# A change to a kernel

A Trainium2 kernel in raw Bass. Each change is traced through the code before it is run; then its result is given, and at the end why.

## The inputs

From the reference program:

~~~python
kernel_name = 'mk_vit_tower_d1_tok_img768_r4_bb1511'
~~~

The reference program's inputs, by name, type and shape:

~~~text
x: float32 [16, 3, 96, 96]
L0_tok_ln1_w: float32 [768]
L0_tok_ln1_b: float32 [768]
L0_tok_W: float32 [768, 192]
L0_tok_b: float32 [192]
L0_tok_ln2_w: float32 [192]
L0_tok_ln2_b: float32 [192]
L0_tok_cls: float32 [1, 192]
L0_tok_pos: float32 [37, 192]
L0_attn_gamma: float32 [192]
L0_attn_W_in: float32 [384, 192]
L0_attn_b_in: float32 [384]
L0_attn_conv_w: float32 [384, 4]
L0_attn_A: float32 [384, 16]
L0_attn_Bp: float32 [384, 16]
L0_attn_C: float32 [384, 16]
L0_attn_W_out: float32 [192, 384]
L0_attn_b_out: float32 [192]
L0_ffn_moe0_W1: float32 [192, 768]
L0_ffn_moe0_b1: float32 [768]
L0_ffn_moe0_W2: float32 [768, 192]
L0_ffn_moe0_b2: float32 [192]
L0_ffn_A1_W: float32 [5, 192, 768]
L0_ffn_A1_b: float32 [5, 768]
L0_ffn_A2_W: float32 [5, 768, 192]
L0_ffn_A2_b: float32 [5, 192]
L0_ffn_G_W: float32 [6, 192, 2]
L0_ffn_mids: int32 [64]
~~~

## The kernel

This version passes the check below. Parts that the changes do not touch are left out, as marked.

~~~python
import math
import concourse.bass as bass
from concourse import mybir
from contextlib import ExitStack
def vit_tower_kernel(nc, x, ln1_w, ln1_b, tok_W, tok_b, ln2_w, ln2_b, cls, pos,
                     gamma, W_in, b_in, conv_w, A, Bp, C, W_out, b_out,
                     m0_W1, m0_b1, m0_W2, m0_b2, A1_W, A1_b, A2_W, A2_b, G_W, out):
    F32 = mybir.dt.float32
    ALU = mybir.AluOpType
    ACT = mybir.ActivationFunctionType
    AX = mybir.AxisListType
    MUL, ADD, SUB = ALU.mult, ALU.add, ALU.subtract
    NB, NC, IMG, _ = x.shape
# ... lines 14 to 16 left out
    D = tok_W.shape[1]
    DL, DR = 128, D - 128
    S = NH * NW
    T = S + 1
    NS = NB * S
# ... lines 22 to 34 left out
    KC = NC * H2
    HH = HID // 2
    M2 = M // 2
    EPS5, EPS6 = 1e-5, 1e-6
    NBG = [3, 2, 3, 2, 3, 3]
    B0 = [0, 14, 3, 6, 8, 11]
    NG = len(NBG)
# ... lines 42 to 45 left out
    RW = 96
    ST = 4 * NW
    XC = NS - 2 * S + RW + ST
    EO = [0, 2, 1]
    C1 = -math.pi / 72
    COEF = [C1 ** n / math.factorial(n) * (-1) ** (n // 2) for n in range(1, 14, 2)]
# ... lines 52 to 56 left out
    PT = 120
    WARM, WARM2 = 10, 2
    KP = 72
    ctx = ExitStack()
    with ctx:
# ... lines 62 to 73 left out
        def sem(name):
            return ctx.enter_context(nc.semaphore(name))
        ident = sb("ident", [128, 128])
# ... lines 77 to 79 left out
        eps5 = sb("eps5", [128, 1])
        neg_half = sb("neg_half", [128, 1])
        Fk = sb("Fk", [KP, 2 * S + T])
# ... lines 83 to 86 left out
        tb_v = sb("tb_v", [128, 2, S])
        tb_n = sb("tb_n", [128, 2, S])
        tb_s = sb("tb_s", [128, 2, S])
# ... lines 90 to 92 left out
        GW = 3 * CLS + 2 + 4 * S
        G = sb("G", [PT, GW])
        gC1, gA1, gA0 = G[:, 0:CLS], G[:, CLS:2 * CLS + 1], G[:, 2 * CLS + 1:3 * CLS + 2]
        gB2, gB1 = G[:, 3 * CLS + 2:3 * CLS + 2 + 2 * S], G[:, 3 * CLS + 2 + 2 * S:GW]
# ... lines 97 to 102 left out
        xT = within(xT_area, 0, [128, KC, XC])
# ... lines 104 to 116 left out
        tokb = sb("tokb", [RW + ST, D])
        nmask = sb("nmask", [ST, NW])
        eps_rows = sb("eps_rows", [ST, 2])
        fold_rows = sb("fold_rows", [KP, D + 1])
# ... lines 121 to 136 left out
        KT = sb("KT", [KP, E])
# ... lines 138 to 151 left out
        ms1T = sb("ms1T", [KP, NS])
        st2 = sb("st2", [CLS, NG, 6])
        ag2 = sb("ag2", [CLS, NG, 2])
        ve2 = sb("ve2", [CLS, NG])
        rs2 = sb("rs2", [128, NG])
        h = sb("h", [CLS + 1, NG, D])
        h2 = sb("h2", [CLS + 1, NG, D])
        st3 = sb("st3", [CLS + 1, NG, 6])
        ag3 = sb("ag3", [CLS + 1, NG, 2])
        s3 = sb("s3", [CLS + 1, NG, 2])
        one3 = sb("one3", [CLS + 1, NG])
        nm3 = sb("nm3", [CLS + 1, NG])
        xs = sb("xs", [CLS + 1, NG, D])
        r = sb("r", [CLS + 1, NG, D])
# ... lines 166 to 174 left out
        st4 = sb("st4", [CLS + 1, NG, 6])
        ag4 = sb("ag4", [CLS + 1, NG, 2])
        ve4 = sb("ve4", [CLS + 1, NG])
        rs4 = sb("rs4", [CLS + 1, NG])
        x4TT = sb("x4TT", [128, 2, NB, T])
        xcL = sb("xcL", [128, 4, NB, 2])
        xcR = sb("xcR", [128, 4, NB, 2])
# ... lines 182 to 204 left out
        ps = ctx.enter_context(nc.psum_tensor("ps", [128, 8, 512], F32))
        h_dram = nc.dram_tensor("h_scratch", [NB, T, D], F32).ap()
        DG = S * (CLS + 1)
        ZR, ZC = 4, 84
        g_dram = nc.dram_tensor("g_scratch", [2 * S * ZR * ZC], F32).ap()
        g_half = [g_dram[3 * DG * i:3 * DG * (i + 1)] for i in range(2)]
        g_rows = [a[0:CLS * CLS].rearrange("(q c) -> q c", c=CLS) for a in g_half]
        l_ln1, l_gam, l_bin, l_ssm, l_cw, l_tokb, l_cls, l_ln2, l_pos, l_b1, l_bout, l_b2 = [sem(f"l_{n}") for n in (
# ... lines 213 to 219 stand in the diff
        s_h3, l_h3c, s_out = [sem(n) for n in ("s_h3", "l_h3c", "s_out")]
        l_h3q = [sem(f"l_h3q{q}") for q in range(NQ)]
        pool_step, ident_ready, const_ready, table_ready, posb_ready, perm_ready, co_ready, K_ready = [sem(n) for n in (
            "pool_step", "ident_ready", "const_ready", "table_ready", "posb_ready", "perm_ready", "co_ready",
# ... lines 224 to 231 stand in the diff
        h_free, h2_ready, rc_ready, xs_ready, Y_ready, u_ready, h3_ready, x4_ready = [sem(n) for n in (
            "h_free", "h2_ready", "rc_ready", "xs_ready", "Y_ready", "u_ready", "h3_ready", "x4_ready")]
        xc_ready, gmax_ready, oc_ready, o_ready, plo_ready, phi_ready = [sem(n) for n in (
            "xc_ready", "gmax_ready", "oc_ready", "o_ready", "plo_ready", "phi_ready")]
        warm_ready, x0v_ready, x0p_ready, t_xh = [sem(n) for n in ("warm_ready", "x0v_ready", "x0p_ready", "t_xh")]
        sig_ready, xr_ready, rows_ready, rs1_ready, xT_ready, wT_ready = [sem(n) for n in (
            "sig_ready", "xr_ready", "rows_ready", "rs1_ready", "xT_ready", "wT_ready")]
        rs2_ready, rs3_ready, r_ready, KT_ready, Kh_ready, bK_ready, w0_ready, ob_ready, Psb_ready = [
            sem(n) for n in ("rs2_ready", "rs3_ready", "r_ready", "KT_ready", "Kh_ready", "bK_ready",
                             "w0_ready", "ob_ready", "Psb_ready")]
        x4T_cls, x4T_half, x4T_ready, hid_ready, hlo_ready, hhi_ready, hpar_ready, hcls_ready, gexp_ready, opar_ready = [
            sem(n) for n in (
            "x4T_cls", "x4T_half",
            "x4T_ready", "hid_ready", "hlo_ready", "hhi_ready", "hpar_ready", "hcls_ready", "gexp_ready",
            "opar_ready")]
        t_X = [sem("t_X0"), sem("t_X1")]
        t_gT, t_dR = sem("t_gT"), sem("t_dR")
        t_x, t_rows, t_ms1, t_h, t_w, t_K, t_Kh, t_d, t_ob, t_P, t_O, t_x4 = [sem(f"t_{n}") for n in (
            "x", "rows", "ms1", "h", "w", "K", "Kh", "d", "ob", "P", "O", "x4")]
        t_g, t_uplo, t_uphi, t_tlo, t_thi, t_dnpar, t_dncls, t_oc, t_up, t_dn = [sem(f"t_{n}") for n in (
# ... lines 252 to 272 left out
            return ps[:, b:b + 2, :].rearrange("p k (s c) -> p (k s) c", s=2)[:, 0:3]
        def width(g):
            return 2 * ROWS[g] + (1 if g == 0 else 0)
        def mcols(g):
            c0 = width(g - 1) if g % 2 else 0
            return slice(c0, c0 + width(g))
# ... lines 279 to 286 stand in the diff
        block = ctx.enter_context(nc.Block())
        @block.sync
        def _(sp):
            def load_x(c, hh):
                sp.dma_start(x_sb[:, c, HB * IMG * hh:HB * IMG * (hh + 1)],
                             x[:, c].rearrange("b (n h q) w -> h b n (q w)", n=NH, h=H2)[hh]).then_inc(l_x[c][hh], 16)
# ... lines 293 to 301 left out
            load_W(0, 1)
            load_x(1, 1)
            load_W(1, 1)
            load_x(2, 0)
            load_x(2, 1)
            sp.dma_start(Win_sb[:, :, 0:D], W_in.rearrange("(p e) d -> p e d", e=ET)).then_inc(l_Win, 16)
# ... lines 308 to 314 stand in the diff
            sp.dma_start(posb[0:CLS, :], pos[1:T].unsqueeze(0).broadcast_to([3, S, D])).then_inc(l_pos, 16)
            sp.dma_start(posb[CLS:CLS + 1, :], pos[0:1]).then_inc(l_pos, 16)
            sp.dma_start(h[CLS:CLS + 1, 0, :], cls).then_inc(l_cls, 16)
            sp.dma_start(WoutL[:, :], W_out[0:DL]).then_inc(l_Wout, 16)
            sp.dma_start(WoutR[:, :], W_out[D - 128:D]).then_inc(l_Wout, 16)
            sp.wait_ge(const_ready, 5)
            sp.dma_start(g_dram.rearrange("(p a c) -> p a c", a=ZR, c=ZC),
                         Fz[:, 0:ZC].unsqueeze(1).broadcast_to([2 * S, ZR, ZC])).then_inc(s_gz, 16)
# ... lines 323 to 331 left out
            for i in range(2):
                sp.dma_start(g_half[i].rearrange("(b r) -> b r", b=3)[:, 0:S * CLS]
                             .rearrange("b (f c) -> f b c", c=CLS)[:, :, 0:S],
                             gT[S * i:S * (i + 1), :].unsqueeze(1).broadcast_to([S, 3, S])).then_inc(s_gd, 16)
# ... lines 336 to 338 left out
            sp.wait_ge(Gz_ready, 1)
# ... lines 340 to 353 left out
            sp.dma_start(A2bc[:, :], A2_b[0:NLO].unsqueeze(1).broadcast_to([NLO, 2 * NB, D])).then_inc(l_A2b, 16)
            sp.dma_start(A2bp[:, :], A2_b[NLO:NEXP].unsqueeze(0).broadcast_to([NLO * NB, NHI, D])).then_inc(l_A2b, 16)
# ... lines 356 to 368 left out
            sp.dma_start(h_dram[:, 0, :].unsqueeze(0), h3[CLS:CLS + 1, 0, :].unsqueeze(1).broadcast_to([1, NB, D])
# ... lines 370 to 375 left out
            sp.wait_ge(t_h, NG)
# ... lines 377 to 397 left out
        def _(pool):
            g_ = nc.gpsimd
            n_step = [0]
            def step(ins):
                n_step[0] += 1
                ins.then_inc(pool_step, 1)
                return n_step[0]
            k = step(g_.memset(ident[:, :], 0.0))
# ... lines 406 to 416 left out
            g_.affine_select(out=ident[:, :], in_=ident[:, :], compare_op=ALU.not_equal, fill=1.0,
                             base=0, pattern=[[-1, 128]], channel_multiplier=1).then_inc(ident_ready, 1)
# ... lines 419 to 424 left out
            g_.memset(eps5[:, :], EPS5).then_inc(const_ready, 1)
# ... lines 426 to 435 left out
            pool.wait_ge(const_ready, 5)
            g_.affine_select(out=nmask[:, :], in_=nmask[:, :], compare_op=ALU.is_ge, fill=0.0,
                             base=3, pattern=[[4, NW]], channel_multiplier=-1).then_inc(mask_ready, 1)
            def line_up(i):
                c, hh = chunks[i]
                pool.wait_ge(l_x[c][hh], 16)
# ... lines 442 to 457 stand in the diff
            k = step(g_.tensor_tensor(powr[:, 0, :], ssm[:, 1].rearrange("p e n -> p (e n)"),
                                      ssm[:, 2].rearrange("p e n -> p (e n)"), MUL))
            pool.wait_ge(pool_step, k)
            k = step(g_.tensor_tensor(powr[:, 1, :], powr[:, 0, :], sA, MUL))
            base, cur, i = sA, 2, 0
            while cur < T:
# ... lines 464 to 467 left out
                for c0 in range(0, n, 8):
                    c1 = min(c0 + 8, n)
                    ins = g_.tensor_tensor(powr[:, cur + c0:cur + c1, :], powr[:, c0:c1, :],
                                           base.unsqueeze(1).broadcast_to([128, c1 - c0, ET * NST]), MUL)
# ... lines 472 to 479 left out
            g_.tensor_tensor(posb[0:CLS, :], posb[0:CLS, :], ln2b_bc[:, :], ADD).then_inc(posb_ready, 1)
            pw4 = powr.rearrange("p k (e n) -> p k e n", e=ET)
            n = NST
            while n > 1:
# ... lines 484 to 486 left out
                k = step(g_.tensor_tensor(dst, pw4[:, :, :, 0:n], pw4[:, :, :, n:2 * n], ADD))
            pool.wait_ge(l_cw, 16)
            pool.wait_ge(pool_step, k)
            for j in range(DC):
                dst = Kk[:, :, :] if j == 0 else ktmp[:, j, j:T, :]
                k = step(g_.tensor_tensor(dst, Gk[:, 0:T - j, :],
                                          cw[:, :, DC - 1 - j].unsqueeze(1).broadcast_to([128, T - j, ET]), MUL))
            for j in range(1, DC):
                pool.wait_ge(pool_step, k)
                ins = g_.tensor_tensor(Kk[:, j:T, :], Kk[:, j:T, :], ktmp[:, j, j:T, :], ADD)
# ... lines 497 to 500 left out
            def residual_scales(g):
# ... lines 502 to 504 left out
                g_.tensor_scalar(one3[0:n, g:g + 1], s3[0:n, g, 0:1], 1.0, 1.0, MUL, ADD).then_inc(co_ready, 1)
                pool.wait_ge(pool_step, k)
                g_.tensor_tensor(nm3[0:n, g:g + 1], nm3[0:n, g:g + 1], s3[0:n, g, 0:1], MUL).then_inc(co_ready, 1)
            def add_ob(g):
                n = FULL[g]
                pool.wait_ge(r_ready, g + 1)
                if g == 0:
                    pool.wait_ge(ob_ready, 1)
                    pool.wait_ge(l_bout, 16)
                    k = step(g_.tensor_tensor(ob[:, :], ob[:, :], bout_bc[:, :], ADD))
                    pool.wait_ge(pool_step, k)
                g_.tensor_tensor(r[0:n, g, :], r[0:n, g, :], ob[0:n, :], ADD).then_inc(rob_ready, 1)
            def root4(g):
                n = FULL[g]
                pool.wait_ge(var4, g + 1)
                k = step(g_.tensor_scalar(ve4[0:n, g:g + 1], ag4[0:n, g, 1:2], EPS5, 1.0, ADD, MUL))
                pool.wait_ge(pool_step, k)
                g_.tensor_tensor(rs4[0:n, g:g + 1], ve4[0:n, g:g + 1], neg_half[0:n, :], ALU.pow).then_inc(rs4_ready, 1)
            def root2(g):
                n = ROWS[g]
                pool.wait_ge(var2, g + 1)
                g_.tensor_tensor(rs2[0:n, g:g + 1], ve2[0:n, g:g + 1], neg_half[0:n, :], ALU.pow
                                 ).then_inc(rs2p_ready, 1)
            def add_cls():
                pool.wait_ge(w0_ready, 1)
                k = step(g_.tensor_tensor(u1[:, :, 0], Kk[:, :, 0], w0[:, 0:1].broadcast_to([128, T]), MUL))
                k = step(g_.tensor_tensor(u1[:, :, 1:3], Kk[:, :, 2:0:-1],
                                          w0[:, 1:3].unsqueeze(1).broadcast_to([128, T, 2]), MUL))
                pool.wait_ge(pool_step, k)
                pool.wait_ge(bK_ready, 3)
                g_.tensor_tensor(u_rep[:, :, 0:CLS].rearrange("p e (b t) -> p e b t", b=3),
# ... lines 536 to 541 stand in the diff
            residual_scales(1)
            g_.memset(hid_par[:, :, :, CT // 2:], 0.0).then_inc(pads_ready, 1)
            for j in range(2):
                g_.tensor_scalar(perm[:, :, :, j],
                                 ident[:, 64 * j:64 * j + CT // 2].rearrange("p (i b) -> p i b", b=NB),
                                 1.0, 1.0, MUL, MUL).then_inc(perm_ready, 1)
            residual_scales(2)
# ... lines 549 to 556 left out
            for g in range(2, NG):
# ... lines 558 to 561 left out
            for g in range(NG):
                b1 = B0[g] + NBG[g]
                pool.wait_ge(x4T_ready, g + 1)
                g_.tensor_scalar(xcR[:, 0:3, B0[g]:b1], x4TT[:, 1, B0[g]:b1, 0:NCLS]
                                 .rearrange("p b (i j) -> p i b j", j=2), 1.0, 1.0, MUL, MUL).then_inc(xRc_ready, 1)
            pool.wait_ge(l_b2, 16)
            for q in range(NQ):
                pool.wait_ge(l_h3q[q], 16)
                g_.tensor_tensor(h3q[:, q, :], h3q[:, q, :], m0b2_bc[0:QR, :], ADD).then_inc(hq_ready, 1)
        @block.scalar
        def _(act):
            a_ = nc.scalar
            def copy(dst, src, **kw):
                return a_.activation(dst, src, ACT.Identity, **kw)
            act.dma_start(ln1_rows[0:H2, :], ln1_w.rearrange("(h q) -> h q", h=H2)).then_inc(l_ln1, 16)
            act.dma_start(ln1_rows[H2:2 * H2, :], ln1_b.rearrange("(h q) -> h q", h=H2)).then_inc(l_ln1, 16)
            for i, v in enumerate((A, Bp, C)):
                act.dma_start(ssm[:, i].rearrange("p e n -> p (e n)"), v.rearrange("(p e) n -> p (e n)", e=ET)
# ... lines 580 to 585 stand in the diff
                copy(xr[:, i].rearrange("p n (y w) -> p n y w", y=HB),
                     x_pix[:, c, hh * HB:(hh + 1) * HB].rearrange("p y n w -> p n y w")).then_inc(xr_ready, 1)
            def put_xT(i):
                c, hh = chunks[i]
                b0 = 2 * (i % 2)
                act.wait_ge(t_x, i + 1)
                copy(xT[:, i, 0:NS].rearrange("p (q g n) -> p g q n", g=2, n=3),
                     ps[:, b0:b0 + 2, 0:3 * BH].rearrange("p g (q n) -> p g q n", n=3),
                     scale=ln1_col[:, 0, hh, c:c + 1]).then_inc(xT_ready, 1)
            act.wait_ge(ln1_ready, 1)
            act.wait_ge(t_xh, 1)
            copy(xT[:, 0, 0:NS].rearrange("p (q n) -> p q n", n=NW)[:, :, 0:3],
                 ps[:, 0, 0:3 * BH].rearrange("p (q n) -> p q n", n=3),
                 scale=ln1_col[:, 0, 0, 0:1]).then_inc(xT_ready, 1)
# ... lines 600 to 608 left out
            copy(gT[:, :], ps[0:2 * S, 6, 0:S]).then_inc(gT_ready, 1)
# ... lines 610 to 616 left out
            a_.activation(ms1[:, :, 2], ms1[:, :, 1], ACT.Sqrt, bias=eps5[0:BH, :]).then_inc(rs1_ready, 1)
            act.wait_ge(F_ready, 4)
            F6 = F[0:2 * S, 0:6 * S].rearrange("p (s c) -> p s c", s=2)
            copy(F2.rearrange("p (s c) -> p s c", s=2), F6[:, :, 0:2 * S]).then_inc(Fc_ready, 1)
            act.wait_ge(const_ready, 4)
            copy(Fk[0:T, 0:2 * S].rearrange("p (s f) -> p s f", s=2), F6[0:T, :, 0:S]).then_inc(Fc_ready, 1)
# ... lines 623 to 626 left out
            def roots3(g):
                n = FULL[g]
                act.wait_ge(var3, g + 1)
                a_.activation(s3[0:n, g, 0:1], ag3[0:n, g, 1:2], ACT.Sqrt, bias=eps5[0:n, :]).then_inc(rs3_ready, 1)
                a_.activation(s3[0:n, g, 1:2], ag3[0:n, g, 1:2], ACT.Sqrt).then_inc(rs3_ready, 1)
            def put_r(g):
                n = FULL[g]
                act.wait_ge(co_ready, 2 * (g + 1))
                copy(r[0:n, g, :], h2[0:n, g, :], bias=nm3[0:n, g:g + 1], scale=one3[0:n, g:g + 1]
                     ).then_inc(r_ready, 1)
            def put_dM(p):
# ... lines 638 to 642 left out
                copy(dM[:, 0:n], ps[:, 0, 0:n]).then_inc(dM_ready, 1)
            def put_dR(p):
                act.wait_ge(t_dR, p + 1)
                copy(dR[:, 0:width(2 * p)], rbank(p)[:, 0:width(2 * p)]).then_inc(dR_ready, 1)
            def put_P(g):
# ... lines 648 to 651 left out
                copy(Psb[g % 2][0:rows, 0:nt], ps[0:rows, 5 + g % 2, 0:nt * D].rearrange("p (s d) -> p s d", s=nt)
                     ).then_inc(Psb_ready, 1)
# ... lines 654 to 658 left out
            copy(WinT[:, :], ps[:, 6, 0:E], scale=gcol[:, 0:1]).then_inc(wT_ready, 1)
            act.wait_ge(t_w, 2)
            copy(WinR[:, :], ps[:, 6, 0:E], scale=gcol[:, 1:2]).then_inc(wT_ready, 1)
            roots3(1)
            act.wait_ge(t_w, 3)
            copy(WoutT[:, 2, :], ps[:, 3, 0:D]).then_inc(wT_ready, 1)
            act.wait_ge(t_K, 1)
            copy(KT[0:T, :], ps[0:T, 6, 0:E]).then_inc(KT_ready, 1)
# ... lines 667 to 671 left out
            copy(kr[:, :, :], kh[:, :, 0:S], scale=1.0 / S).then_inc(Kh_ready, 1)
            K2b = K2.rearrange("p e s (b f) -> p e s b f", f=S)
            for s in range(2):
                copy(K2b[:, :, s], kh[:, :, S:2 * S].unsqueeze(2).broadcast_to([128, 3, 3, S]),
                     scale=(1.0 if s else -1.0) / S).then_inc(Kh_ready, 1)
            roots3(3)
            act.wait_ge(l_bin, 16)
            for i, e in enumerate(EO):
                copy(bK[:, i, :], kh[:, i, 2 * S:], scale=bin_col[:, e:e + 1]).then_inc(bK_ready, 1)
            act.wait_ge(t_w, 4)
            copy(WoutT[:, 0:2, :], ps[:, 5, 0:2 * D].rearrange("p (e d) -> p e d", e=2)).then_inc(wT_ready, 1)
# ... lines 683 to 691 left out
            copy(ob[:, :], ps[0:CLS + 1, 5, D:2 * D]).then_inc(ob_ready, 1)
            put_r(2)
            put_dM(2)
            put_dR(2)
            act.wait_ge(rc_ready, NG)
            a_.activation(table_row[:, 2:3], ones[:, 0:1], ACT.Gelu)
            put_r(3)
            put_r(4)
            put_P(2)
# ... lines 701 to 707 stand in the diff
                for to, of, s in parts:
                    if g == 0:
                        copy(x4TT[to, s, :, 0], src[of, s, CLS:CLS + 1].broadcast_to([128 if s == 0 else DR, NB])
                             ).then_inc(x4T_cls, 1)
                    ins = copy(x4TT[to, s, B0[g]:B0[g] + NBG[g], 1:T],
                               src[of, s, 0:ROWS[g]].rearrange("p (b t) -> p b t", t=S))
                    if to.start == DR:
                        ins.then_inc(x4T_ready, 1)
# ... lines 716 to 738 left out
            act.wait_ge(pads_ready, 4)
            for q in range(2):
                act.wait_ge(t_tlo, q + 1)
                copy(hid_par[:, M2 * q:M2 * (q + 1), :, 0:CT // 2],
                     ps[:, 6 + q, 0:M2 * CT].rearrange("p (m c j) -> p m j c", m=M2, j=2)).then_inc(hpar_ready, 1)
            for q in range(2):
                act.wait_ge(t_thi, q + 1)
                copy(hid_cls[:, M2 * q:M2 * (q + 1)].rearrange("p m (c j) -> p m j c", j=2),
# ... lines 747 to 751 left out
            copy(o_par[:, :], ps[:, 6, 0:D]).then_inc(opar_ready, 1)
        @block.vector
        def _(dve):
            v = nc.vector
            n_step = [0]
            def step(ins):
                n_step[0] += 1
                ins.then_inc(vec_step, 1)
                return n_step[0]
# ... lines 761 to 766 stand in the diff
            k = step(v.tensor_reduce(tcol[:, :], pt[:, :], AX.X, ADD))
            dve.wait_ge(vec_step, k)
            v.tensor_scalar(tb_v[:, 0], vf[:, :], tcol[:, 0:1], None, MUL).then_inc(vec_step, 1)
            n_step[0] += 1
            k = step(v.tensor_scalar(tb_v[:, 1], vf[:, :], tcol[:, 0:1], -float(S), MUL, ADD))
            dve.wait_ge(vec_step, k)
            k = step(v.tensor_scalar(tb_n[:, :, :], tb_v[:, :, :], 1.0 / (4 * S), MAGIC, MUL, ADD))
            dve.wait_ge(vec_step, k)
            k = step(v.tensor_scalar(tb_n[:, :, :], tb_n[:, :, :], MAGIC, 4.0 * S, SUB, MUL))
            dve.wait_ge(vec_step, k)
            k = step(v.tensor_tensor(tb_v[:, :, :], tb_v[:, :, :], tb_n[:, :, :], SUB))
            dve.wait_ge(vec_step, k)
            k = step(v.scalar_tensor_tensor(tb_v[:, :, :], tb_v[:, :, :], -1.0, tb_v[:, :, :], MUL, ALU.max))
            dve.wait_ge(vec_step, k)
# ... lines 781 to 791 stand in the diff
                            1.0, None, MUL).then_inc(x0v_ready, 1)
            dve.wait_ge(t_ln1, 1)
# ... lines 794 to 814 stand in the diff
                                blk[:, b:b + 1].unsqueeze(2).broadcast_to([128, 2, S]), MUL).then_inc(F_ready, 1)
            v.tensor_scalar(F[:, FC - 1:FC], ident[:, CLS:CLS + 1], 1.0, None, MUL).then_inc(F_ready, 1)
            for c in range(2):
                for hh in range(H2):
# ... lines 819 to 836 stand in the diff
                    k = step(v.bn_stats(st1[:, nw, 2 + hh, :], x_pix[:, 2, HB * hh:HB * (hh + 1), nw, :]))
            dve.wait_ge(vec_step, k)
# ... lines 839 to 851 stand in the diff
                                nmask[:, :].unsqueeze(1).broadcast_to([ST, q1 - q0, NW]), MUL).then_inc(ms1Tv_ready, 1)
            def center(g):
                n = ROWS[g]
                dve.wait_ge(t_h, 2 * (g // 2) + 2)
                k = step(v.bn_stats(st2[0:n, g, :], hbank(g)[:, 0:D]))
                dve.wait_ge(vec_step, k)
                k = step(v.bn_aggr(ag2[0:n, g, :], st2[0:n, g, :]))
                dve.wait_ge(vec_step, k)
                v.tensor_tensor(ve2[0:n, g:g + 1], hbank(g)[:, D:D + 1], ag2[0:n, g, 1:2], ADD).then_inc(var2, 1)
# ... lines 861 to 866 left out
            def tokens(g):
# ... lines 868 to 872 left out
                else:
                    dve.wait_ge(rs2p_ready, g - 1)
                if g == 0:
                    dve.wait_ge(posb_ready, 1)
                    dve.wait_ge(l_cls, 16)
                    dve.wait_ge(pads_ready, 3)
                dve.wait_ge(h_free, g + 1)
                v.scalar_tensor_tensor(h2[0:n, g, :], h[0:n, g, :], rs2[0:n, g:g + 1], posb[0:n, :], MUL, ADD
                                       ).then_inc(h2_ready, 1)
            def spread(g):
                n = FULL[g]
                dve.wait_ge(h2_ready, g + 1)
                k = step(v.bn_stats(st3[0:n, g, :], h2[0:n, g, :]))
                dve.wait_ge(vec_step, k)
                v.bn_aggr(ag3[0:n, g, :], st3[0:n, g, :]).then_inc(var3, 1)
            def normed(g):
                n = FULL[g]
                dve.wait_ge(rs3_ready, 2 * (g + 1))
                k = step(v.scalar_tensor_tensor(s3[0:n, g, 1:2], s3[0:n, g, 0:1], EPS6, s3[0:n, g, 1:2], MUL, ADD))
                dve.wait_ge(vec_step, k)
                v.reciprocal(s3[0:n, g, :], s3[0:n, g, :]).then_inc(rc_ready, 1)
                dve.wait_ge(rc_ready, g + 1)
# ... lines 895 to 901 stand in the diff
                if g == 0:
                    dve.wait_ge(Kh_ready, 3)
                    dve.wait_ge(t_h, NG)
                    v.tensor_scalar(w0[:, :], xbank(0)[:, :, FC - 1], 1.0, None, MUL).then_inc(w0_ready, 1)
                ya, yb = YA[:, :, 0:2 * n], YB[:, :, 0:2 * n]
                if g >= 1:
                    dve.wait_ge(Y_ready, g)
# ... lines 909 to 914 stand in the diff
                dve.wait_ge(vec_step, k)
                if g >= 4:
                    dve.wait_ge(t_P, 2)
                v.tensor_tensor(Y[g // 2 % 2][:, :, ycols(g)], ya, yb, ADD).then_inc(Y_ready, 1)
            def class_columns(g):
                b1 = B0[g] + NBG[g]
                dve.wait_ge(x4T_ready, g + 1)
                v.tensor_scalar(xcL[:, 0:3, B0[g]:b1], x4TT[:, 0, B0[g]:b1, 0:NCLS]
                                .rearrange("p b (i j) -> p i b j", j=2), 1.0, None, MUL).then_inc(xc_ready, 1)
            def norm4(g):
# ... lines 925 to 927 left out
                v.tensor_tensor(h3[0:n, g, :], oslot(g), r[0:n, g, :], ADD).then_inc(h3_ready, 1)
# ... lines 929 to 938 left out
            center(0)
            take(0)
            center(1)
            tokens(0)
            spread(0)
            take(1)
            tokens(1)
            normed(0)
            spread(1)
            center(2)
            take(2)
            normed(1)
            center(3)
            tokens(2)
            spread(2)
# ... lines 954 to 964 stand in the diff
            spread(4)
            take(5)
# ... lines 967 to 974 stand in the diff
            apply4(0)
            apply4(1)
            multiply(4)
            multiply(5)
            norm4(2)
            norm4(3)
# ... lines 981 to 986 left out
            step(v.tensor_reduce(cmask.rearrange("p (i j) -> p i j", j=2),
                                 ident[0:CT, 0:CT].rearrange("p (i b j) -> p i j b", b=NB, j=2), AX.X, ADD))
            for g in range(NG):
# ... lines 990 to 992 left out
            k = step(v.tensor_tensor(gsel[:, :, :], ps[0:CT, 0, 0:2 * NCLS]
                                     .rearrange("p (i j) -> p i j", j=2),
                                     cmask[:, :].unsqueeze(2).broadcast_to([CT, NCLS, 2]), MUL))
            dve.wait_ge(vec_step, k)
            k = step(v.tensor_reduce(lg[:, :], gsel[:, :, :].rearrange("p i j -> p j i"), AX.X, ADD))
            dve.wait_ge(vec_step, k)
            k = step(v.tensor_reduce(g_mx[:, :], lg[:, :], AX.X, ALU.max))
            dve.wait_ge(vec_step, k)
            v.tensor_scalar(g_d[:, :], lg[:, :], g_mx[:, 0:1], None, SUB).then_inc(gmax_ready, 1)
            def finish(q):
                dve.wait_ge(t_dn, q + 1)
                dve.wait_ge(hq_ready, q + 1)
                v.tensor_tensor(o[:, q, :], ps[0:QR, DN_BANK[q], 0:D], h3q[:, q, :], ADD).then_inc(o_ready, 1)
# ... lines 1006 to 1008 left out
            v.tensor_tensor(hid_lo.rearrange("p (k f) -> p k f", k=2), ps[0:CT, 6:8, 0:HH],
                            A1b_lo.rearrange("p (k f) -> p k f", k=2), ADD).then_inc(plo_ready, 1)
            dve.wait_ge(t_uphi, 1)
            for k in range(2):
                v.tensor_tensor(hid_hi[:, HH * k:HH * (k + 1)], ps[:, 3 + k, 0:HH], A1b_hi[:, HH * k:HH * (k + 1)], ADD
                                ).then_inc(phi_ready, 1)
            dve.wait_ge(gexp_ready, 1)
            k = step(v.tensor_reduce(g_s[:, :], g_e[:, :], AX.X, ADD))
# ... lines 1017 to 1021 left out
            k = step(v.tensor_reduce(g_mx[:, :], g_p[:, :], AX.X, ALU.min))
# ... lines 1023 to 1027 left out
            k = step(v.tensor_reduce(g_s[:, :], g_p[:, :], AX.X, ADD))
# ... lines 1029 to 1038 left out
            k = step(v.scalar_tensor_tensor(h3c[:, :], A2bc[:, :], gate[:, 1:2], h3c[:, :], MUL, ADD))
            dve.wait_ge(vec_step, k)
            k = step(v.scalar_tensor_tensor(h3c[:, :], A2bp[:, :], gate[:, 0:1], h3c[:, :], MUL, ADD))
# ... lines 1042 to 1044 left out
            k = step(v.scalar_tensor_tensor(oc1, ps[0:CT, 7, 0:D], gate[:, 1:2], h3c[:, :], MUL, ADD))
            dve.wait_ge(vec_step, k)
            dve.wait_ge(t_oc, 1)
            v.scalar_tensor_tensor(oc, ps[0:CT, 0, 0:D], gate[:, 0:1], oc1, MUL, ADD).then_inc(oc_ready, 1)
            finish(3)
        @block.tensor
        def _(pe):
# ... lines 1052 to 1059 left out
            pe.wait_ge(ident_ready, 1)
            pe.wait_ge(l_ln1, 32)
            for c in range(NC):
                ins = t.transpose(ps[:, 7, 2 * H2 * c:2 * H2 * (c + 1)],
                                  ln1_rows.rearrange("p (q c) -> p c q", c=NC)[:, c], ident[0:2 * H2, 0:2 * H2])
            ins.then_inc(t_ln1, 1)
            def turn(i):
# ... lines 1067 to 1072 left out
                if i == 2:
                    pe.wait_ge(xTv_ready, 1)
                for nw in range(NW):
# ... lines 1076 to 1079 left out
                    ins = t.transpose(out_, xr[:, i, nw, :], ident[0:BH, 0:BH])
                ins.then_inc(t_x, 1)
            def product(i, gs):
# ... lines 1083 to 1085 left out
                if i == 0:
                    pe.wait_ge(xTv_ready, 1)
                for g in gs:
                    if g == 1:
                        pe.wait_ge(cols_ready, 3)
                    out_ = hbank(g)[:, 0:D] if g != 1 else ps[0:RW + ST, 4, D + 1:2 * D + 1]
                    ins = mm(out_, xT[:, i, xcols(g)], W_sb[:, hh, c, :], i == 0 and g % 2 == 0, False)
                    if g == 1 and i == KC - 1:
                        ins.then_inc(t_rows, 1)
            def fold(gs):
                for g in gs:
                    mm(hbank(g), ms1T[:, cols(g)], fold_rows[:, :], False, True).then_inc(t_h, 1)
            def turn_Win():
                pe.wait_ge(l_Win, 32)
                pe.wait_ge(gT_ready, 1)
                for e in range(ET):
                    ins = t.transpose(ps[:, 6, e * 128:(e + 1) * 128], Win_sb[:, e, 0:DL], ident[:, :])
                ins.then_inc(t_w, 1)
            def turn_Win_rest():
                pe.wait_ge(wT_ready, 1)
                for e in range(ET):
                    ins = t.transpose(ps[:, 6, e * 128:(e + 1) * 128], Win_sb[:, e, DL:], ident[:, :])
                ins.then_inc(t_w, 1)
            def turn_Wout(e, bank, c0):
                L, R = [a.rearrange("p (q e) -> p e q", e=ET)[:, e] for a in (WoutL, WoutR)]
                t.transpose(ps[:, bank, c0 + D - 128:c0 + D], R, ident[:, :])
                return t.transpose(ps[:, bank, c0:c0 + DL], L, ident[:, :])
# ... lines 1113 to 1117 left out
            pe.wait_ge(tab_ready, 1)
            t.transpose(ps[0:2 * S, 6, 0:128], tb_n.rearrange("p s f -> p (s f)"), ident[:, :]).then_inc(t_gT, 1)
# ... lines 1120 to 1132 left out
            t.transpose(ps[0:ST, 0, 0:BH], ms1.rearrange("p n k -> p (n k)"), ident[0:BH, 0:BH]).then_inc(t_ms1, 1)
            product(2, [2, 3])
            pe.wait_ge(rows_ready, 1)
            pe.wait_ge(ms1Tv_ready, 2)
# ... lines 1137 to 1140 left out
            pe.wait_ge(ms1Tv_ready, 3)
# ... lines 1142 to 1151 left out
            def transform(g):
                pe.wait_ge(xs_ready, g + 1)
                if g == 0:
                    pe.wait_ge(xT_ready, 6)
                    pe.wait_ge(ms1Tv_ready, 3)
                    pe.wait_ge(F_ready, 4)
                elif g == 1:
# ... lines 1159 to 1164 left out
            def transform_rest(p):
                if p == 0:
                    pe.wait_ge(wT_ready, 3)
                elif p == 1:
                    pe.wait_ge(bK_ready, 3)
                else:
                    pe.wait_ge(Psb_ready, 2)
# ... lines 1172 to 1177 left out
            def project_in(g):
                X, L, k = xbank(g), dM[:, mcols(g)], g % 2
                w = width(g)
                mm(X[:, 0, 0:w], WinT[:, 0:128], L, k == 0, k == 1)
                mm(X[:, 1, 0:w], WinT[:, 256:384], L, False, k == 1)
                ins = mm(X[:, 2, 0:w], WinT[:, 128:256], L, k == 0, k == 1)
# ... lines 1184 to 1209 left out
            def project_out(g):
                pe.wait_ge(Y_ready, g + 1)
                if g >= 2:
                    pe.wait_ge(Psb_ready, g - 1)
                if g == 0:
                    pe.wait_ge(h_free, 4)
                    pe.wait_ge(wT_ready, 4)
                if g == 1:
# ... lines 1218 to 1225 stand in the diff
                                 WoutT[:, e, :], i == 0, i == ET - 1)
                ins.then_inc(t_P, 1)
            def invert(g):
                out_ = oslot(g)
                P0, P1 = Psb
                pe.wait_ge(Psb_ready, 2 * (g // 2) + 2 if g < 4 else g + 1)
                if g == 0:
                    pe.wait_ge(h_free, 6)
                    pe.wait_ge(l_Gt, 16 * 7)
                elif g < NG - 1:
                    pe.wait_ge(h3_ready, g)
                else:
                    pe.wait_ge(Y_ready, NG)
                R, RA = FULL[g], 2 * CLS - PT
                if g >= 4:
                    mm(out_, gA0[0:CLS, 0:R], Psb[g % 2][0:CLS, 0], True, False)
                    ins = mm(out_, gC1[0:CLS, 0:R], Psb[g % 2][0:CLS, 1], False, True)
                elif g % 2 == 0:
                    mm(out_, gA0[:, 0:R], P0[:, 0], True, False)
                    ins = mm(out_, gA1[0:RA, 0:R], P1[0:RA, 0], False, True)
                else:
                    mm(out_, gB1[:, 0:R], P1[:, 0], True, False)
                    ins = mm(out_, gB2[:, 0:R], P1[:, 1], False, True)
                ins.then_inc(t_O, 1)
            def turn_x4(g):
                n = FULL[g]
# ... lines 1252 to 1263 stand in the diff
            pe.wait_ge(K_ready, 1)
            pe.wait_ge(wT_ready, 2)
            for e in range(ET):
                ins = t.transpose(ps[0:T, 6, e * 128:(e + 1) * 128], Kk[:, :, e], ident[:, :])
            ins.then_inc(t_K, 1)
            transform(1)
# ... lines 1270 to 1290 left out
            pe.wait_ge(Psb_ready, 1)
            for i, e in enumerate(EO):
                ins = mm(ps[0:CLS + 1, 5, D:2 * D], u_rep[:, i, :], WoutT[:, e, :], i == 0, i == ET - 1)
            ins.then_inc(t_ob, 1)
            invert(0)
            transform(5)
# ... lines 1297 to 1305 stand in the diff
            invert(2)
            project_out(4)
            invert(3)
            project_out(5)
            turn_x4(2)
            invert(4)
            invert(5)
            turn_x4(3)
            def up(s, js):
                for j in js:
                    u, m = STEPS[s][j]
                    b0, nb = UPB[u]
                    pe.wait_ge(x4T_ready, (4, 6)[u])
                    mm(upslot(s, j), W1_sb[:, m * 128:(m + 1) * 128], x4TT[:, 0, b0:b0 + nb, NCLS:T], j < 2, False)
            def up_first():
                for b0, nb, n in ((B0[0], NBG[0] + NBG[2], 3), (B0[3], NBG[3], 4)):
                    pe.wait_ge(x4T_ready, n)
# ... lines 1323 to 1341 left out
            c_main, c_rest = [a.rearrange("p i b j -> p (i b j)") for a in (xcL, xcR)]
            p_main, p_rest = [a.rearrange("p i b j -> p j (i b)") for a in (xcL, xcR)]
# ... lines 1344 to 1348 left out
            pe.wait_ge(h3_ready, NG)
# ... lines 1350 to 1355 left out
            pe.wait_ge(Psb_ready, NG)
            down(0)
            pe.wait_ge(l_G, 32)
            pe.wait_ge(xc_ready, NG)
            pe.wait_ge(h3_ready, NG)
            mm(ps[0:CT, 0, 0:2 * NCLS], c_main[:, 0:CT], GL.rearrange("p i j -> p (i j)"),
               True, False)
            pe.wait_ge(xRc_ready, NG)
# ... lines 1364 to 1367 left out
            pe.wait_ge(Psb_ready, NG)
            pe.wait_ge(pads_ready, 4)
# ... lines 1370 to 1390 left out
            for m in range(M):
                ins = t.transpose(ps[:, 6 + m // M2, (m % M2) * CT:(m % M2 + 1) * CT], hid_lo[:, m * 128:(m + 1) * 128],
                                  ident[0:CT, 0:CT])
# ... lines 1394 to 1396 left out
            for m in range(M):
                ins = t.transpose(ps[:, 3 + m // M2, (m % M2) * 128:(m % M2 + 1) * 128],
                                  hid_hi[:, m * 128:(m + 1) * 128], ident[:, :])
# ... lines 1400 to 1441 left out
~~~

## The check

Each version is built for the chip and then run in the instruction-level simulator with its race detector on. The run must end, and the outputs must be finite and agree with the reference within bounds. A version can fail by a data race, a semaphore race, a deadlock, NaN or inf, wrong values, a read of memory that it has not written, or a refusal by the build. The simulator fills memory that was never written with NaN and refuses most reads of bytes that still belong to an earlier tile.

## Change 1, to the kernel above

~~~diff
--- before.py
+++ after.py
@@ -213,7 +213,7 @@
             "ln1", "gam", "bin", "ssm", "cw", "tokb", "cls", "ln2", "pos", "b1", "bout", "b2")]
         l_x = [[sem(f"l_x{c}{hh}") for hh in range(H2)] for c in range(NC)]
         l_tokW = [[sem(f"l_tokW{hh}{k}") for k in range(2)] for hh in range(H2)]
-        t_ln1, ln1_ready, pool_zero = sem("t_ln1"), sem("ln1_ready"), sem("pool_zero")
+        t_ln1, ln1_ready, pads0, rows0 = sem("t_ln1"), sem("ln1_ready"), sem("pads0"), sem("rows0")
         l_Win, l_Wout, l_G, l_A1, l_A1b, l_A2, l_A2b, l_W1, l_W2 = [sem(f"l_{n}") for n in (
             "Win", "Wout", "G", "A1", "A1b", "A2", "A2b", "W1", "W2")]
         s_gz, s_gd, l_Gt = [sem(n) for n in ("s_gz", "s_gd", "l_Gt")]
@@ -224,8 +224,8 @@
             "K_ready")]
         rob_ready, rs4_ready, xRc_ready, hq_ready, xrp_ready = [sem(n) for n in (
             "rob_ready", "rs4_ready", "xRc_ready", "hq_ready", "xrp_ready")]
-        xTv_ready, ms1Tv_ready, rs2p_ready, tab_ready, mask_ready, ms1z_ready, Gz_ready = [sem(n) for n in (
-            "xTv_ready", "ms1Tv_ready", "rs2p_ready", "tab_ready", "mask_ready", "ms1z_ready", "Gz_ready")]
+        xTv_ready, ms1Tv_ready, rs2p_ready, tab_ready, mask_ready, Gz_ready = [sem(n) for n in (
+            "xTv_ready", "ms1Tv_ready", "rs2p_ready", "tab_ready", "mask_ready", "Gz_ready")]
         gT_ready, Fc_ready, dM_ready, dR_ready = [sem(n) for n in ("gT_ready", "Fc_ready", "dM_ready", "dR_ready")]
         vec_step, pads_ready, F_ready, cols_ready, var1, var2, var3, var4 = [sem(n) for n in (
             "vec_step", "pads_ready", "F_ready", "cols_ready", "var1", "var2", "var3", "var4")]
@@ -279,8 +279,8 @@
         def rbank(p):
             return ps[:, 6 if p else 3, :]
         def x4bank(g):
-            if g == 1:
-                return ps[:, 5, 256:512].rearrange("p (s c) -> p s c", s=2)
+            if g < 2:
+                return ps[:, 0, 256 * g:256 * (g + 1)].rearrange("p (s c) -> p s c", s=2)
             return ps[:, 6 if g == NG - 1 else 0, :].rearrange("p (s c) -> p s c", s=2)
         def oslot(g):
             return ps[0:FULL[g], 7, (g % 2) * D:(g % 2 + 1) * D] if g < NG - 1 else ps[0:FULL[g], 4, 0:D]
@@ -308,7 +308,7 @@
             sp.dma_start(Win_sb[:, :, D:], W_in[:, DL:D].rearrange("(p e) d -> p e d", e=ET)).then_inc(l_Win, 16)
             sp.dma_start(cw.rearrange("p e n -> p (e n)"), conv_w.rearrange("(p e) n -> p (e n)", e=ET)
                          ).then_inc(l_cw, 16)
-            sp.wait_ge(pool_zero, 1)
+            sp.wait_ge(pads0, 1)
             sp.dma_start(tokb[RW + 2:RW + ST:4, :], tok_b.partition_broadcast(NW)).then_inc(l_tokb, 16)
             sp.dma_start(ln2w_bc[:, :], ln2_w.partition_broadcast(CLS)).then_inc(l_ln2, 16)
             sp.dma_start(ln2b_bc[:, :], ln2_b.partition_broadcast(CLS)).then_inc(l_ln2, 16)
@@ -442,16 +442,10 @@
                 g_.tensor_scalar(xr[:, i].rearrange("p n (y w) -> p n y w", y=HB),
                                  x_pix[:, c, hh * HB:(hh + 1) * HB].rearrange("p y n w -> p n y w"),
                                  1.0, 1.0, MUL, MUL).then_inc(xrp_ready, 1)
-            g_.memset(tokb[RW:RW + ST, :], 0.0).then_inc(pool_zero, 1)
-            pool.wait_ge(pool_zero, 1)
-            g_.memset(xT[:, :, NS:], 0.0).then_inc(pool_zero, 1)
             pool.wait_ge(l_x[0][0], 16)
             g_.tensor_scalar(xr[:, 0, 3:].rearrange("p n (y w) -> p n y w", y=HB),
                              x_pix[:, 0, 0:HB].rearrange("p y n w -> p n y w")[:, 3:],
                              1.0, 1.0, MUL, MUL).then_inc(x0p_ready, 1)
-            g_.memset(fold_rows[:, :], 0.0).then_inc(pool_zero, 1)
-            g_.memset(ms1T[:, :], 0.0).then_inc(ms1z_ready, 1)
-            g_.memset(G[:, :], 0.0).then_inc(Gz_ready, 1)
             line_up(1)
             pool.wait_ge(sig_ready, 1)
             sA = ssm[:, 0].rearrange("p e n -> p (e n)")
@@ -536,6 +530,7 @@
                                  u1[:, 1:T, :].rearrange("p t e -> p e t").unsqueeze(2).broadcast_to([128, 3, 3, S]),
                                  bK[:, :, 1:T].unsqueeze(2).broadcast_to([128, 3, 3, S]), ADD).then_inc(u_ready, 1)
                 g_.tensor_tensor(u_rep[:, :, CLS], u1[:, 0, :], bK[:, :, 0], ADD).then_inc(u_ready, 1)
+            g_.memset(G[:, :], 0.0).then_inc(Gz_ready, 1)
             root2(2)
             residual_scales(0)
             root2(3)
@@ -580,6 +575,8 @@
                               ).then_inc(l_ssm, 16)
             act.wait_ge(const_ready, 3)
             a_.activation(table_row[:, 0:1], ones[:, 0:1], ACT.Sigmoid)
+            copy(fold_rows[:, :], eps5[0:KP, 0:1].broadcast_to([KP, D + 1]), scale=0.0).then_inc(rows0, 1)
+            copy(ms1T[:, :], eps5[0:KP, 0:1].broadcast_to([KP, NS]), scale=0.0).then_inc(rows0, 1)
             def line_up(i):
                 c, hh = chunks[i]
                 act.wait_ge(l_x[c][hh], 16)
@@ -701,7 +698,7 @@
             put_r(5)
             put_P(3)
             def put_x4T(g):
-                act.wait_ge(t_x4, g + 1)
+                act.wait_ge(t_x4, max(g + 1, 2))
                 src = x4bank(g)
                 parts = [(slice(0, 128), slice(0, 128), 0), (slice(0, DR), slice(0, DR), 1),
                          (slice(DR, 128), slice(0, DR), 1)]
@@ -761,6 +758,8 @@
             v.memset(warm_sb[:, :], 1.0).then_inc(warm_ready, 1)
             v.memset(rs2[96:128, 0:1], 1.0).then_inc(pads_ready, 1)
             v.memset(ms1[:, :, 3], 1.0).then_inc(cols_ready, 1)
+            v.memset(tokb[RW:RW + ST, :], 0.0).then_inc(pads0, 1)
+            v.memset(xT[:, :, NS:], 0.0).then_inc(pads0, 1)
             dve.wait_ge(table_ready, 3)
             k = step(v.tensor_tensor(pt[:, :], pt[:, :], blk[:, :], MUL))
             dve.wait_ge(vec_step, k)
@@ -781,11 +780,6 @@
             k = step(v.tensor_scalar(tb_v[:, :, :], tb_v[:, :, :], float(S), None, SUB))
             dve.wait_ge(vec_step, k)
             k = step(v.tensor_tensor(tb_s[:, :, :], tb_v[:, :, :], tb_v[:, :, :], MUL))
-            dve.wait_ge(vec_step, k)
-            k = step(v.tensor_scalar(tb_n[:, :, :], tb_s[:, :, :], COEF[6], None, MUL))
-            for c in COEF[5:3:-1]:
-                dve.wait_ge(vec_step, k)
-                k = step(v.scalar_tensor_tensor(tb_n[:, :, :], tb_n[:, :, :], c, tb_s[:, :, :], ADD, MUL))
             dve.wait_ge(l_x[0][0], 16)
             v.tensor_scalar(xr[:, 0, 0:3].rearrange("p n (y w) -> p n y w", y=HB),
                             x_pix[:, 0, 0:HB].rearrange("p y n w -> p n y w")[:, 0:3],
@@ -794,21 +788,26 @@
             v.tensor_scalar(ln1_col.rearrange("p i h c -> p c i h"),
                             ps[:, 7, 0:NC * 2 * H2].rearrange("p (c i h) -> p c i h", c=NC, i=2),
                             1.0, None, MUL).then_inc(ln1_ready, 1)
-            for c in COEF[3:0:-1]:
+            dve.wait_ge(vec_step, k)
+            k = step(v.tensor_scalar(tb_n[:, :, :], tb_s[:, :, :], COEF[6], None, MUL))
+            for c in COEF[5:2:-1]:
                 dve.wait_ge(vec_step, k)
                 k = step(v.scalar_tensor_tensor(tb_n[:, :, :], tb_n[:, :, :], c, tb_s[:, :, :], ADD, MUL))
-            dve.wait_ge(vec_step, k)
-            v.scalar_tensor_tensor(tb_n[:, :, :], tb_n[:, :, :], COEF[0], tb_v[:, :, :], ADD, MUL).then_inc(tab_ready, 1)
             dve.wait_ge(ln1_ready, 1)
             dve.wait_ge(t_x, 1)
             v.tensor_scalar(xT[:, 0, 0:NS].rearrange("p (q n) -> p q n", n=NW)[:, :, 3:6],
                             ps[:, 1, 0:3 * BH].rearrange("p (q n) -> p q n", n=3),
                             ln1_col[:, 0, 0, 0:1], None, MUL).then_inc(xTv_ready, 1)
-            dve.wait_ge(pool_zero, 2)
+            dve.wait_ge(pads0, 2)
             for i in range(2):
                 v.tensor_scalar(xT[:, :, XC - ST:].rearrange("p (c h) (n k) -> p c h n k", h=H2, k=4)[:, :, :, :, 2 * i],
                                 ln1_col[:, i].rearrange("p h c -> p c h").unsqueeze(3).broadcast_to([128, NC, H2, NW]),
                                 1.0 if i else -1.0, None, MUL).then_inc(cols_ready, 1)
+            for c in COEF[2:0:-1]:
+                dve.wait_ge(vec_step, k)
+                k = step(v.scalar_tensor_tensor(tb_n[:, :, :], tb_n[:, :, :], c, tb_s[:, :, :], ADD, MUL))
+            dve.wait_ge(vec_step, k)
+            v.scalar_tensor_tensor(tb_n[:, :, :], tb_n[:, :, :], COEF[0], tb_v[:, :, :], ADD, MUL).then_inc(tab_ready, 1)
             dve.wait_ge(tab_ready, 1)
             for b in range(3):
                 v.tensor_tensor(F[:, 0:6 * S].rearrange("p (s b f) -> p s b f", s=2, b=3)[:, :, b], tb_n[:, :, :],
@@ -819,18 +818,6 @@
                     dve.wait_ge(l_x[c][hh], 16)
                 for nw in range(NW):
                     step(v.bn_stats(st1[:, nw, c, :], x_pix[:, c, :, nw, :]))
-            dve.wait_ge(ident_ready, 1)
-            step(v.tensor_reduce(eps_rows[:, 0:1], ident[0:ST, 1:ST:4], AX.X, ADD))
-            k = step(v.tensor_reduce(eps_rows[:, 1:2], ident[0:ST, 3:ST:4], AX.X, ADD))
-            dve.wait_ge(vec_step, k)
-            k = step(v.tensor_scalar(eps_rows[:, 1:2], eps_rows[:, 1:2], EPS5, None, MUL))
-            dve.wait_ge(vec_step, k)
-            k = step(v.tensor_tensor(eps_rows[:, 0:1], eps_rows[:, 0:1], eps_rows[:, 1:2], ADD))
-            dve.wait_ge(vec_step, k)
-            dve.wait_ge(pool_zero, 3)
-            step(v.tensor_scalar(fold_rows[0:ST, D:D + 1], eps_rows[:, 0:1], EPS5, None, MUL))
-            v.memset(xcR[:, 3], 0.0).then_inc(pads_ready, 1)
-            v.memset(xcL[:, 3], 0.0).then_inc(pads_ready, 1)
             for hh in range(H2):
                 dve.wait_ge(l_x[2][hh], 16)
                 for nw in range(NW):
@@ -839,13 +826,24 @@
             for nw in range(NW):
                 ins = v.bn_aggr(ms1[:, nw, 0:2], st1[:, nw].rearrange("p c s -> p (c s)"))
             ins.then_inc(var1, 1)
+            dve.wait_ge(ident_ready, 1)
+            step(v.tensor_reduce(eps_rows[:, 0:1], ident[0:ST, 1:ST:4], AX.X, ADD))
+            k = step(v.tensor_reduce(eps_rows[:, 1:2], ident[0:ST, 3:ST:4], AX.X, ADD))
+            dve.wait_ge(vec_step, k)
+            k = step(v.tensor_scalar(eps_rows[:, 1:2], eps_rows[:, 1:2], EPS5, None, MUL))
+            dve.wait_ge(vec_step, k)
+            k = step(v.tensor_tensor(eps_rows[:, 0:1], eps_rows[:, 0:1], eps_rows[:, 1:2], ADD))
+            dve.wait_ge(vec_step, k)
+            dve.wait_ge(rows0, 2)
+            step(v.tensor_scalar(fold_rows[0:ST, D:D + 1], eps_rows[:, 0:1], EPS5, None, MUL))
+            v.memset(xcR[:, 3], 0.0).then_inc(pads_ready, 1)
+            v.memset(xcL[:, 3], 0.0).then_inc(pads_ready, 1)
             dve.wait_ge(t_rows, 1)
             dve.wait_ge(l_tokb, 16)
             v.tensor_tensor(fold_rows[0:ST, 0:D], ps[RW:RW + ST, 4, D + 1:2 * D + 1], tokb[RW:RW + ST, :], ADD
                             ).then_inc(rows_ready, 1)
             dve.wait_ge(t_ms1, 1)
             dve.wait_ge(mask_ready, 1)
-            dve.wait_ge(ms1z_ready, 1)
             for q0, q1 in ((0, 3 * NH), (BH - 2 * NH, BH), (3 * NH, BH - 2 * NH)):
                 v.tensor_tensor(ms1T[0:ST, NW * q0:NW * q1].rearrange("p (q n) -> p q n", n=NW),
                                 ps[0:ST, 0, q0:q1].unsqueeze(2).broadcast_to([ST, q1 - q0, NW]),
@@ -895,7 +893,7 @@
                 dve.wait_ge(var3, g + 1)
                 v.tensor_scalar(xs[0:n, g, 0:D], h2[0:n, g, :], ag3[0:n, g, 0:1], s3[0:n, g, 1:2], SUB, MUL
                                 ).then_inc(xs_ready, 1)
-            def multiply(g):
+            def multiply(g, between=None):
                 n = ROWS[g]
                 X = xbank(g)[:, :, 0:2 * n]
                 dve.wait_ge(t_X[g % 2], 3 * (g // 2 + 1))
@@ -909,6 +907,8 @@
                 step(v.tensor_tensor(ya.rearrange("p e (q f) -> p e q f", f=S),
                                      X.rearrange("p e (q f) -> p e q f", f=S),
                                      kr[:, :, :].unsqueeze(2).broadcast_to([128, 3, 2 * NBG[g], S]), MUL))
+                if between is not None:
+                    normed(between)
                 k = step(v.tensor_tensor(yb.rearrange("p e (s c) -> p e s c", s=2),
                                          X.rearrange("p e (s c) -> p e s c", s=2)[:, :, ::-1],
                                          K2[:, :, :, 0:n], MUL))
@@ -954,11 +954,11 @@
             take(3)
             tokens(3)
             normed(2)
+            spread(3)
+            center(4)
+            normed(3)
             multiply(0)
-            spread(3)
-            normed(3)
             multiply(1)
-            center(4)
             take(4)
             center(5)
             tokens(4)
@@ -967,8 +967,7 @@
             tokens(5)
             normed(4)
             spread(5)
-            normed(5)
-            multiply(2)
+            multiply(2, between=5)
             multiply(3)
             norm4(0)
             norm4(1)
@@ -1218,8 +1217,6 @@
                     pe.wait_ge(dR_ready, 2)
                 if g == 3:
                     pe.wait_ge(dR_ready, 3)
-                if g == 4:
-                    pe.wait_ge(x4T_ready, 2)
                 for j, (pair, c0, n) in enumerate(PTILES[g]):
                     for i, e in enumerate(EO):
                         ins = mm(ps[0:n, 5 + g % 2, j * D:(j + 1) * D], Y[pair % 2][:, i, c0:c0 + n],
@@ -1252,12 +1249,10 @@
                 pe.wait_ge(x4_ready, g + 1)
                 if g == 0:
                     pe.wait_ge(dM_ready, 3)
-                elif g == 1:
-                    pe.wait_ge(Psb_ready, 3)
-                elif g < NG - 1:
+                elif g == NG - 1:
+                    pe.wait_ge(Psb_ready, NG)
+                elif g > 1:
                     pe.wait_ge(x4T_ready, g)
-                else:
-                    pe.wait_ge(Psb_ready, NG)
                 t.transpose(x4bank(g)[:, 0, 0:n], x4[0:n, g, 0:DL], ident[0:n, 0:n])
                 t.transpose(x4bank(g)[0:DR, 1, 0:n], x4[0:n, g, DL:D], ident[0:n, 0:n]).then_inc(t_x4, 1)
             transform(0)
@@ -1297,9 +1292,9 @@
             transform_rest(2)
             pe.wait_ge(ob_ready, 1)
             project_out(2)
-            invert(1)
             project_in_even(2)
             project_in_odd(2)
+            invert(1)
             project_out(3)
             turn_x4(0)
             turn_x4(1)
~~~

### Trace

**Step 1. The diff, hunk by hunk.**
- Semaphores: `pool_zero` and `ms1z_ready` go; `pads0` and `rows0` come.
- `x4bank`: groups 0 and 1 become the two 256-column halves of bank 0; bank 5 is no longer used.
- SP: the `tokb` DMA waits `pads0` 1.
- Pool: five memsets leave the front; the `G` memset returns before `root2(2)`.
- ACT: `fold_rows` and `ms1T` are zeroed by `copy(..., scale=0.0)`, `rows0` +1 each.
- `put_x4T`: waits `max(g + 1, 2)`.
- DVE: memsets of `tokb` and `xT` tails; polynomial on `tb_n` split differently; the `eps_rows` block moves after `var1`; the `ms1z_ready` wait goes.
- `multiply(g, between)`; `spread(3)`, `center(4)`, `normed(3)` move ahead of `multiply(0)`; `normed(5)` moves inside `multiply(2)`.
- PE: `project_out(4)` loses `x4T_ready` 2; `turn_x4` waits change; `invert(1)` moves behind `project_in_odd(2)`.

**Step 2. `pads0`.** Can a wait for 1 be met by the wrong increment? Both come from DVE, `tokb` first, then `xT`. The Trainium skill's PSUM page calls the VectorE queue strict FIFO, so 1 means `tokb`. SP then writes rows 98, 102, ... of `tokb`, after the memset. DVE itself waits `pads0` 2 before writing the ±1 columns of `xT`. Partition start 96 with 24 rows stays inside one quadrant.

**Step 3. The ACT zeros.** `copy` is Identity with immediate scale 0, so 0·1e-5 + 0 = 0, provided `eps5` is written. ACT stands behind `const_ready` 3. Is `eps5` among the first three increments? Lines 419 to 424 are left out, so the ordinal is not printed. The later `ACT.Sqrt, bias=eps5[0:BH, :]` precedes ACT's own wait for `const_ready` 4, which fits an ordinal of at most three but does not prove it, since lines 610 to 616 are hidden.
Readers: DVE waits `rows0` 2 before writing `fold_rows[0:ST, D:D + 1]`, and writes `ms1T` later in the same stream. PE's fold comes behind `rows_ready` and `ms1Tv_ready`, both incremented after that wait. The dropped `ms1z_ready` is thereby covered.

**Step 4. `eps_rows` moved.** The waits on `k` between its steps move with it. `pads_ready` order: rs2 pad 1, `xcR` 2, `xcL` 3, Pool's `hid_par` 4. Could Pool's arrive early and satisfy the DVE wait for 3 in `tokens(0)`? That wait is on DVE behind its own three, and Pool's memset follows `residual_scales(1)`, later than `normed(0)`. The wait for 4 on ACT and PE needs all.

**Step 5. The polynomial.** Old order of coefficients: 6; 5, 4; 3, 2, 1; 0. New: 6; `COEF[5:2:-1]` = 5, 4, 3; `COEF[2:0:-1]` = 2, 1; 0. Same values. The first read of `tb_s` is behind `dve.wait_ge(vec_step, k)` with k still that of the `tb_s` product, since the two copies between do not call `step`. Each later pass waits too.
DVE now waits `t_x` 1 before it raises `tab_ready`. Could PE wait `tab_ready` before `turn(0)`? PE's `tab_ready` wait stands at line 1118, with 1113 to 1117 left out. Those lines decide whether `turn(0)` comes first; nothing printed shows the opposite. `cols_ready` 3, which `product(0, ...)` may need for g = 1, is now raised before `tab_ready`, so that edge only loosens.

**Step 6. `G` later on Pool.** SP stops at `Gz_ready` 1. Pool ahead of the memset needs `l_x`, `l_ln2`, `l_pos`, `l_cw`, which SP issues earlier; `l_ssm` is ACT's. The printed Pool waits ahead of it name nothing SP issues afterwards. `invert(0)` still reads `G` behind `l_Gt` 112.

**Step 7. Bank 0 shared by x4 groups 0 and 1.** KP = 72 matches 2·S with S = 36, so FULL[0] = 109, inside the 128-column slots; the class column 108 fits. `turn_x4(0)` waits `dM_ready` 3, so the last transform result is out of bank 0. `turn_x4(1)` writes columns 256 and up with no new wait: transposes on one queue complete in order and nothing accumulates there. Could ACT read half 0 while PE writes half 1? That would be a bank collision; `act.wait_ge(t_x4, max(g + 1, 2))` closes it. `turn_x4(2)` rewrites bank 0 behind `x4T_ready` 2, after both reads. `project_out(4)` on bank 5 keeps `Psb_ready` 3, and no x4 data is there now.
Deadlock? `put_x4T(0)` now needs `apply4(1)`: DVE `norm4(1)`, Pool `root4(1)`, PE `invert(1)`. ACT has issued `put_P(3)` by then, and PE runs `turn_x4(1)` straight after `turn_x4(0)`. No circle.

**Step 8. `normed(5)` inside `multiply(2)`.** `transform(5)` on PE waits `xs_ready` 6, now raised only after DVE passes `t_X[0]` ≥ 6. Is `project_in` of pair 1 issued before `transform(5)`? From `invert(0)` the printed order is `transform(5)`, `transform_rest(2)`, `project_out(2)`; the last needs `multiply(2)`. So pair 1 must already stand before line 1290. `rs3_ready` 12 needs `spread(5)`, ahead on DVE. ACT's `rc_ready` 6 wait comes after `put_dR(2)`, whose input this frees. Inside, `normed` has its own local k; the outer k is taken at `yb`, later than the `ya` step, so the sum sees both.

**Step 9. `normed(3)` and `center(4)` ahead of `multiply(0)`.** `roots3(3)` follows ACT's Kh copies; `multiply(0)` itself waits `Kh_ready` 3, so those copies never depended on it. `roots3(3)` needs `spread(3)`, now earlier. `center(4)` waits `t_h` 6, so no fold writes its bank; `invert(0)` waits `h_free` 6, released by a take after it. Whether the last folds precede `transform(3)` sits in hidden lines; `transform(0)` already waits `xT_ready` 6 and `ms1Tv_ready` 3, inputs of the products and of the folds.

**Step 10. `invert(1)` later.** Before, its `pe.wait_ge(h3_ready, g)` with g = 1 came before `project_in_even(2)`, and implied DVE was past `multiply(3)`. Now PE reaches `project_in_odd(2)` with the printed waits showing only `Y_ready` 3, from `project_out(2)`. If the X banks of group 5 are those of group 3, a write may meet `multiply(3)`'s read. A `Y_ready` 4 wait would have to stand in `project_in_even` or `project_in_odd`, in lines 1184 to 1209, which are left out, as is the start of `xbank`. No printed line shows the conflict or its absence. `invert(1)` itself keeps the bank 7 guard, and `put_P(3)` needs `project_out(3)`, still behind it, so `Psb[1]` is not overwritten early. `invert(1)` waits on `norm4(0)`, reached without any pair 2 product, so no deadlock.

**Step 11. Weighing.** Nothing printed fails. The possible faults, in order of weight, are a race at `project_in_odd(2)`, a stall at `tab_ready`, and an early read of `eps5`, each resting on hidden lines. The riskiest new printed access, two x4 groups in bank 0, is closed by `act.wait_ge(t_x4, max(g + 1, 2))`. The forecast is a pass.

Verdict before the run: it passes the check (chance of passing: 68 in 100).

### Result

The version passed the check. It also gave the right result on a Trainium2 chip.

## Why change 1 passed

A near version deadlocked:

~~~text
DeadlockException: Deadlock detected!
simulate(): machine quiescent with 30 timeline(s) still parked — deadlock:
  core 0 I-1288: parked on SemWait { wait: SyncWait { sync_type: semaphore, id: 208, ant_name: Some("Psb_ready"), wait_mode: sem_ge_imm, wait_value: Some(6), wait_reg: None }, receive_overhead_ns: 29 }
  core 0 I-133: parked on SemWait { wait: SyncWait { sync_type: semaphore, id: 182, ant_name: Some("h3_ready"), wait_mode: sem_ge_imm, wait_value: Some(3), wait_reg: None }, receive_overhead_ns: 0 }
[cut]
~~~

From that version to this one:

~~~diff
--- before.py
+++ after.py
@@ -1250,8 +1250,8 @@
                 if g == 0:
                     pe.wait_ge(dM_ready, 3)
-                elif 2 <= g < NG - 1:
+                elif g == NG - 1:
+                    pe.wait_ge(Psb_ready, NG)
+                elif g > 1:
                     pe.wait_ge(x4T_ready, g)
-                else:
-                    pe.wait_ge(Psb_ready, NG)
                 t.transpose(x4bank(g)[:, 0, 0:n], x4[0:n, g, 0:DL], ident[0:n, 0:n])
                 t.transpose(x4bank(g)[0:DR, 1, 0:n], x4[0:n, g, DL:D], ident[0:n, 0:n]).then_inc(t_x4, 1)
~~~

The place that could most easily have broken is the branch choice in `turn_x4` for g = 1. Here the chain has only `elif g == NG - 1:` and `elif g > 1:` and no bare `else`, so group 1 meets neither and waits only for `x4_ready` 2. Earlier reads of bank 0 are covered by `dM_ready` 3 in `turn_x4(0)`. ACT's read of half 0 is kept off PE's write of half 1 by `act.wait_ge(t_x4, max(g + 1, 2))`.

In the near version `elif 2 <= g < NG - 1` was false for g = 1, so the bare `else` gave group 1 `pe.wait_ge(Psb_ready, NG)`, with NG = 6. That matches I-1288, parked on `Psb_ready` 6. At that point PE has issued `project_out(3)`, which allows `Psb_ready` 4. Counts 5 and 6 need `project_out(4)` and `project_out(5)`, which stand behind `turn_x4(1)` on the same PE stream. I-133, on `h3_ready` 3, is likely a consequence: the third `h3_ready` needs `invert(2)`, also behind `turn_x4(1)`.

The deciding rule comes from the code: a wait early in an engine's program cannot be met by an increment that needs a later instruction of that program.

The trace in hindsight. Step 7 decided it: `turn_x4(1)` has "no new wait", the half-bank read is closed by the `max(g + 1, 2)` wait, and there is "No circle". It did not spell out which branch g = 1 takes, the point where the near version failed.

Steps 3, 4, 5, 8, 9 and 10 rest partly on left-out lines, and S = 36 in step 7 is inferred from KP. The run settles for the simulator the doubts about an unwritten `eps5`, a stall at `tab_ready` and a race at `project_in_odd(2)`. The chip run shows a right result there, though one right result does not exclude a race.

To carry over. When a branch chain that picks a semaphore wait is rearranged, run it for every group index, and check that no increment a wait needs depends on an instruction issued later on the waiting engine.
